# A change to a kernel

A Trainium2 kernel in Tile for eight cores. Each change is traced through the code before it is run; then its result is given, and at the end why.

## The inputs

From the reference program:

~~~python
kernel_name = 'mk_adaln_ffn_d1_seqx_r4_936328'
_drawn_inputs = setup_float32
def setup_float32(seed: int=0):
    np.random.seed(seed)
    _w = jnp.asarray
    def _rec_inputs():
        import jax
        import jax.numpy as jnp
        _rk = jax.random.key(0)
        x = -1.394e-06 + 0.9999 * jax.random.normal(jax.random.fold_in(_rk, 1), (16, 256, 512), jnp.float32)
        _lenS = 256 - jax.random.randint(jax.random.fold_in(_rk, 7), (16,), 0, max(1, 256 // 4) + 1, jnp.int32)
        _lenS2 = 256 - jax.random.randint(jax.random.fold_in(_rk, 8), (16,), 0, max(1, 256 // 4) + 1, jnp.int32)
        cond_2048 = -0.00499425 + 1.0058 * jax.random.normal(jax.random.fold_in(_rk, 11), (16, 512), jnp.float32)
        return (x, cond_2048)
    x, cond_2048 = _rec_inputs()
    def _L0_cond_setup():
        import jax, jax.numpy as jnp
        import numpy as np
        B, T, D = (16, 128, 512)
        key = jax.random.key(0)
        k0, k1, k2, k3 = jax.random.split(key, 4)
        scale = 1.0 / np.sqrt(D)
        return {'initial_state': jax.random.normal(k0, (B, D), jnp.float32), 'inputs': jax.random.normal(k1, (B, T, D), jnp.float32), 'W_ih': jax.random.normal(k2, (D, 3 * D), jnp.float32) * scale, 'W_hh': jax.random.normal(k3, (D, 3 * D), jnp.float32) * scale, 'b_ih': jnp.zeros((3 * D,), jnp.float32), 'b_hh': jnp.zeros((3 * D,), jnp.float32)}
    _L0_cond_all = _L0_cond_setup()
    _L0_cond_in = {k: v for k, v in _L0_cond_all.items() if k in ('W_ih', 'W_hh', 'b_ih', 'b_hh')}
    del _L0_cond_all
    def _L0_ffn_setup():
        import jax, jax.numpy as jnp
        import numpy as np
        TOP_K = 2
        key = jax.random.key(0)
        ks = jax.random.split(key, 5)
        B, T, D, E, H = (4, 512, 512, 8, 352)
        s = 1.0 / np.sqrt(D)
        sh = 1.0 / np.sqrt(H)
        return {'x': jax.random.normal(ks[0], (B, T, D), dtype=jnp.float32), 'Wg': jax.random.normal(ks[1], (E, D), dtype=jnp.float32) * s, 'W1': jax.random.normal(ks[2], (E, H, D), dtype=jnp.float32) * s, 'W2': jax.random.normal(ks[3], (E, H, D), dtype=jnp.float32) * s, 'W3': jax.random.normal(ks[4], (E, D, H), dtype=jnp.float32) * sh}
    _L0_ffn_all = _L0_ffn_setup()
    _L0_ffn_in = {k: v for k, v in _L0_ffn_all.items() if k in ('Wg', 'W1', 'W2', 'W3')}
    del _L0_ffn_all
    return {'x': x, 'cond_2048': cond_2048, 'L0_cond_W_ih': _L0_cond_in['W_ih'], 'L0_cond_W_hh': _L0_cond_in['W_hh'], 'L0_cond_b_ih': _L0_cond_in['b_ih'], 'L0_cond_b_hh': _L0_cond_in['b_hh'], 'L0_ffn_Wg': _L0_ffn_in['Wg'], 'L0_ffn_W1': _L0_ffn_in['W1'], 'L0_ffn_W2': _L0_ffn_in['W2'], 'L0_ffn_W3': _L0_ffn_in['W3']}
def setup_float32(seed=0):
    import zlib
    import numpy as np
    out = dict(_drawn_inputs(seed))
    spreads = {'L0_cond_b_ih': (0.0, 0.1), 'L0_cond_b_hh': (0.0, 0.323)}
    factors = {'cond_2048': 3.616}
    for name, (base, spread) in spreads.items():
        noise = np.random.default_rng([zlib.crc32(name.encode()), seed]).standard_normal(out[name].shape)
        drawn = base * np.exp(spread * noise) if base else spread * noise
        out[name] = jnp.asarray(drawn.astype(out[name].dtype))
    for name, factor in factors.items():
        out[name] = (out[name] * factor).astype(out[name].dtype)
    return out
def setup_inputs():
    return {k: jnp.asarray(v).astype(jnp.bfloat16) for k, v in setup_float32(0).items()}
~~~

## The kernel

This version passes the check below.

~~~python
import concourse.bass as bass
import concourse.tile as tile
from concourse import mybir
from concourse.masks import make_identity
ACT = mybir.ActivationFunctionType
OP = mybir.AluOpType
F32 = mybir.dt.float32
BF = mybir.dt.bfloat16
L = 8
C = 32
NB = 2
NC = NB * C
PASSES = 4
SGN = "aa"
TOL = 2.0 ** -14
def input_shard_spec():
    ax = ("core_a", "core_b", "hbm")
    return {"x": (ax, None, None), "cond_2048": (ax, None)}
def kernel(tc: tile.TileContext, ins: dict, outs: list) -> None:
    nc = tc.nc
    x, cond = ins["x"], ins["cond_2048"]
    wih, whh = ins["L0_cond_W_ih"], ins["L0_cond_W_hh"]
    bih, bhh = ins["L0_cond_b_ih"], ins["L0_cond_b_hh"]
    wg, w1, w2, w3 = ins["L0_ffn_Wg"], ins["L0_ffn_W1"], ins["L0_ffn_W2"], ins["L0_ffn_W3"]
    out = outs[0]
    NT = 22
    with tc.sbuf_pool(name="const", bufs=1) as cp, tc.sbuf_pool(name="work", bufs=2) as wp:
        w3g = tc.sbuf_pool(name="w3p", bufs=1)
        w3p = w3g.__enter__()
        stage = cp.tile([128, 128], BF, name="stage")
        nc.vector.memset(stage[:], 0.0)
        nc.scalar.dma_start(out=stage[0:8, :], in_=cond[:, :].rearrange("b (k p) -> (b k) p", p=128))
        nc.scalar.dma_start(out=stage[8:20, :], in_=bih[:].rearrange("(m p) -> m p", p=128))
        nc.scalar.dma_start(out=stage[20:32, :], in_=bhh[:].rearrange("(m p) -> m p", p=128))
        nc.scalar.dma_start(out=stage[32:64, :], in_=wg[:, :].rearrange("e (k p) -> (e k) p", p=128))
        xt = cp.tile([128, 4, 512], BF, name="xt")
        xf = x[:, :, :].rearrange("b t d -> (b t) d")
        for k in range(4):
            nc.sync.dma_start_transpose(out=xt[:, k, :], in_=xf[:, k * 128:(k + 1) * 128])
        wih_s = cp.tile([128, 4, 1536], BF, name="wih_s")
        whh_s = cp.tile([128, 4, 1536], BF, name="whh_s")
        last = None
        for k in range(4):
            nc.scalar.dma_start(out=wih_s[:, k, :], in_=wih[k * 128:(k + 1) * 128, :])
        for k in range(4):
            last = nc.scalar.dma_start(out=whh_s[:, k, :], in_=whh[k * 128:(k + 1) * 128, :])
        def late(i):
            tc.add_manual_dep(i.ins, last.ins.name, mybir.DependencyInfo(mybir.DependencyClass.Sync, mybir.DependencyReason.DATA), reason="recurrent weights first")
        w1t = cp.tile([128, 4, 2816], BF, name="w1t")
        w2t = cp.tile([128, 4, 2816], BF, name="w2t")
        w3t = cp.tile([128, NT, 512], BF, name="w3t")
        w1f = w1[:, :, :].rearrange("e h d -> (e h) d")
        w2f = w2[:, :, :].rearrange("e h d -> (e h) d")
        w1f = w1[:, :, :].rearrange("e h d -> (e h) d")
        w2f = w2[:, :, :].rearrange("e h d -> (e h) d")
        for k in range(4):
            late(nc.sync.dma_start_transpose(out=w1t[:, k, :], in_=w1f[:, k * 128:(k + 1) * 128]))
            late(nc.sync.dma_start_transpose(out=w2t[:, k, :], in_=w2f[:, k * 128:(k + 1) * 128]))
        w3n = []
        for k in range(4):
            t = w3p.tile([128, 8, 352], BF, name=f"w3n{k}")
            late(nc.sync.dma_start(out=t[:], in_=w3[:, k * 128:(k + 1) * 128, :].rearrange("e p h -> p e h")))
            w3n.append(t)
        for k in range(4):
            late(nc.sync.dma_start_transpose(out=w3t[:, :, k * 128:(k + 1) * 128],
                                        in_=w3n[k][:].rearrange("p e h -> p (e h)")))
        xres = cp.tile([128, 4, 512], BF, name="xres")
        xv = x[:, :, :].rearrange("b (c l) d -> (b c) l d", l=L)
        for lo in range(2):
            late(nc.sync.dma_start(out=xres[lo * 64:(lo + 1) * 64, :, :], in_=xv[:, lo:L:2, :]))
        ident = cp.tile([128, 128], BF, name="ident")
        make_identity(nc, ident[:])
        ones = cp.tile([128, 1], BF, name="ones")
        nc.vector.memset(ones[:], 1.0)
        iota8 = cp.tile([128, 8], F32, name="iota8")
        nc.gpsimd.iota(iota8[:], pattern=[[1, 8]], base=0, channel_multiplier=0,
                       allow_small_or_imprecise_dtypes=True)
        sel = cp.tile([128, 2816], BF, name="sel")
        nc.gpsimd.memset(sel[:], 1.0)
        nc.gpsimd.affine_select(out=sel[:], in_=sel[:], compare_op=OP.is_ge, fill=0.0, base=0,
                                pattern=[[1, 2816]], channel_multiplier=-352)
        nc.gpsimd.affine_select(out=sel[:], in_=sel[:], compare_op=OP.is_ge, fill=0.0, base=351,
                                pattern=[[-1, 2816]], channel_multiplier=352)
        hsx = [cp.tile([128, 4, NB, 34], BF, name=f"hsx{i}") for i in range(2)]
        for i in range(2):
            nc.vector.memset(hsx[i][:], 0.0)
        ha = cp.tile([128, 2, L, NC], BF, name="ha")
        hb = cp.tile([128, 2, L, NC], BF, name="hb")
        hh = [ha, hb]
        brz = cp.tile([128, 12], F32, name="brz")
        bhn = cp.tile([128, 4, NC], BF, name="bhn")
        wgt = cp.tile([128, 4, 8], BF, name="wgt")
        gi = cp.tile([128, 12, L, NC], BF, name="gi")
        with tc.psum_pool(name="ps0", bufs=1) as ps0, tc.psum_pool(name="ps1", bufs=4) as ps1:
            stp = ps0.tile([128, 128], BF, name="stp")
            nc.tensor.transpose(stp[:], stage[:], ident[:])
            nc.vector.tensor_copy(out=brz[:], in_=stp[:, 8:20])
            nc.vector.tensor_tensor(out=brz[:, 0:8], in0=brz[:, 0:8], in1=stp[:, 20:28], op=OP.add)
            for kt in range(4):
                nc.vector.tensor_copy(out=bhn[:, kt, :], in_=stp[:, 28 + kt:29 + kt].to_broadcast([128, NC]))
            nc.vector.tensor_copy(out=wgt[:], in_=stp[:, 32:64].rearrange("p (e k) -> p k e", k=4))
            for i in range(2):
                nc.vector.tensor_copy(out=hsx[i][:, :, :, 1], in_=stp[:, 0:8].rearrange("p (b k) -> p k b", k=4))
            for m in range(12):
                g = ps1.tile([128, 512], F32, name="g")
                for k in range(4):
                    nc.tensor.matmul(g[:], lhsT=wih_s[:, k, m * 128:(m + 1) * 128], rhs=xt[:, k, :],
                                     start=(k == 0), stop=(k == 3))
                src = g[:].rearrange("p (n l) -> p l n", l=L)
                if m % 2:
                    nc.vector.tensor_scalar(out=gi[:, m], in0=src, scalar1=brz[:, m:m + 1], scalar2=None, op0=OP.add)
                else:
                    nc.scalar.activation(out=gi[:, m], in_=src, func=ACT.Identity, bias=brz[:, m:m + 1])
        with tc.psum_pool(name="psg", bufs=1) as pg:
            def one_pass(prev, cur):
                for l in range(L):
                    with tc.manual_schedule(engines={mybir.EngineType.PE, mybir.EngineType.Activation, mybir.EngineType.DVE}):
                        step(prev, cur, l)
            def step(prev, cur, l):
                def hk(k):
                    if l == 0:
                        return prev[:, k, :, 1:33]
                    return hh[k // 2][:, k % 2, l - 1, :]
                def hold(X):
                    if l == 0:
                        return prev[:, 2 * X:2 * X + 2, :, 1:33]
                    return hh[X][:, :, l - 1, :].rearrange("p k (b c) -> p k b c", b=NB)
                ps = {}
                def inject(gname, X):
                    m0 = {"r": 0, "z": 4, "n": 8}[gname]
                    t = pg.tile([128, 2, NC], F32, name=f"p{gname}{X}")
                    ps[gname, X] = t
                    src = bhn[:, 2 * X:2 * X + 2, :] if gname == "n" else gi[:, m0 + 2 * X:m0 + 2 * X + 2, l, :]
                    nc.tensor.matmul(t[:], lhsT=ident[:], rhs=src, start=True, stop=False, skip_group_check=True)
                def mm(gname, X, ks):
                    m0 = {"r": 0, "z": 4, "n": 8}[gname] + 2 * X
                    for mi in range(2):
                        for k in ks:
                            nc.tensor.matmul(ps[gname, X][:, mi, :],
                                             lhsT=whh_s[:, k, (m0 + mi) * 128:(m0 + mi + 1) * 128],
                                             rhs=hk(k), start=False, stop=False, skip_group_check=True)
                KA, KB, KK = (0, 1), (2, 3), (0, 1, 2, 3)
                inject("r", 0)
                inject("n", 0)
                inject("r", 1)
                inject("z", 1)
                inject("z", 0)
                mm("r", 1, KA)
                mm("r", 0, KA)
                mm("n", 0, KA)
                mm("z", 0, KA)
                mm("r", 0, KB)
                mm("z", 0, KB)
                mm("n", 0, KB)
                mm("r", 1, KB)
                inject("n", 1)
                mm("n", 1, KA)
                mm("n", 1, KB)
                mm("z", 1, KB)
                mm("z", 1, KA)
                T = {}
                for X in range(2):
                    for nm in ("r", "z", "zc", "u", "n", "v", "w"):
                        T[nm, X] = wp.tile([128, 2, NC], BF, name=f"{nm}{X}")
                def sig(g, X, scale=1.0, dst=None):
                    nc.scalar.activation(out=T[dst or g, X][:], in_=ps[g, X][:], func=ACT.Sigmoid, scale=scale)
                def tanh(X):
                    nc.scalar.activation(out=T["n", X][:], in_=T["u", X][:], func=ACT.Tanh)
                def f4(a):
                    return a.rearrange("p k (b c) -> p k b c", b=NB)
                def umul(X):
                    nc.vector.tensor_tensor(out=T["u", X][:], in0=ps["n", X][:], in1=T["r", X][:], op=OP.mult)
                def uadd(X):
                    nc.vector.tensor_tensor(out=T["u", X][:], in0=T["u", X][:], in1=gi[:, 8 + 2 * X:10 + 2 * X, l, :], op=OP.add)
                def vmul(X):
                    nc.vector.tensor_tensor(out=f4(T["v", X][:]), in0=f4(T["z", X][:]), in1=hold(X), op=OP.mult)
                def wmul(X):
                    if SGN[X] == "s":
                        nc.vector.scalar_tensor_tensor(out=T["w", X][:], in0=T["z", X][:], scalar=1.0, in1=T["n", X][:],
                                                       op0=OP.subtract, op1=OP.mult)
                        return
                    nc.vector.tensor_tensor(out=T["w", X][:], in0=T["zc", X][:], in1=T["n", X][:], op=OP.mult)
                def hadd(X):
                    hop = OP.subtract if SGN[X] == "s" else OP.add
                    if l < L - 1:
                        nc.vector.tensor_tensor(out=hh[X][:, :, l, :], in0=T["v", X][:], in1=T["w", X][:], op=hop)
                    else:
                        nc.vector.tensor_tensor(out=cur[:, 2 * X:2 * X + 2, :, 2:34], in0=f4(T["v", X][:]),
                                                in1=f4(T["w", X][:]), op=hop)
                sig("r", 0)
                sig("r", 1)
                sig("z", 0)
                sig("z", 0, -1.0, "zc")
                umul(0)
                uadd(0)
                umul(1)
                vmul(0)
                uadd(1)
                tanh(0)
                sig("z", 1)
                sig("z", 1, -1.0, "zc")
                tanh(1)
                wmul(0)
                hadd(0)
                vmul(1)
                wmul(1)
                hadd(1)
            for p in range(PASSES):
                one_pass(hsx[(p + 1) % 2], hsx[p % 2])
            e0, e1 = hsx[0][:, :, :, 2:33], hsx[1][:, :, :, 2:33]
            d = wp.tile([128, 4, NB, 31], F32, name="d")
            q = wp.tile([128, 4, NB, 31], F32, name="q")
            qb = wp.tile([128, 4, NB, 31], BF, name="qb")
            nc.vector.tensor_tensor(out=d[:], in0=e1, in1=e0, op=OP.subtract)
            for k in range(4):
                nc.vector.scalar_tensor_tensor(out=q[:, k], in0=e1[:, k], scalar=-TOL, in1=e1[:, k], op0=OP.mult, op1=OP.mult)
            nc.vector.tensor_tensor(out=d[:], in0=d[:], in1=d[:], op=OP.mult)
            nc.vector.tensor_tensor(out=qb[:], in0=d[:], in1=q[:], op=OP.add)
            chk = pg.tile([1, NB, 31], F32, name="chk")
            for k in range(4):
                nc.tensor.matmul(chk[:], lhsT=ones[:], rhs=qb[:, k], start=(k == 0), stop=(k == 3))
            cm = wp.tile([1, 1], F32, name="cm")
            ci = wp.tile([1, 1], mybir.dt.int32, name="ci")
            nc.vector.tensor_reduce(out=cm[:], in_=chk[:], axis=mybir.AxisListType.XY, op=OP.max)
            nc.vector.tensor_scalar(out=cm[:], in0=cm[:], scalar1=0.0, scalar2=None, op0=OP.is_le)
            nc.vector.tensor_scalar(out=ci[:], in0=cm[:], scalar1=-1.0, scalar2=1.0, op0=OP.mult, op1=OP.add)
            flag = nc.values_load(ci[:], min_val=0, max_val=1)
            with tc.If(flag > 0):
                with tc.For_i(0, (C - PASSES) // 2, 1):
                    one_pass(hsx[1], hsx[0])
                    one_pass(hsx[0], hsx[1])
        for X in range(2):
            nc.vector.tensor_copy(out=hh[X][:, :, L - 1, :].rearrange("p k (b c) -> p k b c", b=NB),
                                  in_=hsx[1][:, 2 * X:2 * X + 2, :, 2:34])
        def hs(k):
            return hh[k // 2][:, k % 2].rearrange("p l n -> p (l n)")
        wt = cp.tile([128, 512], BF, name="wt")
        nc.gpsimd.memset(wt[:], 0.0)
        with tc.psum_pool(name="psr", bufs=1) as pr:
            sc = pr.tile([128, 4, 8], F32, name="sc")
            for j in range(4):
                for k in range(4):
                    nc.tensor.matmul(sc[:, j, :], lhsT=hs(k)[:, j * 128:(j + 1) * 128], rhs=wgt[:, k, :],
                                     start=(k == 0), stop=(k == 3), skip_group_check=True)
            scs = wp.tile([128, 4, 8], F32, name="scs")
            nc.vector.tensor_copy(out=scs[:], in_=sc[:])
            mx = wp.tile([128, 4, 8], F32, name="mx")
            ix = wp.tile([128, 4, 8], mybir.dt.uint32, name="ix")
            ixf = wp.tile([128, 4, 8], F32, name="ixf")
            for j in range(4):
                nc.vector.max(out=mx[:, j, :], in_=scs[:, j, :])
                nc.vector.max_index(out=ix[:, j, :], in_max=mx[:, j, :], in_values=scs[:, j, :])
            nc.vector.tensor_copy(out=ixf[:], in_=ix[:])
            dm = wp.tile([128, 4], F32, name="dm")
            pr1 = wp.tile([128, 4], F32, name="pr1")
            pr2 = wp.tile([128, 4], F32, name="pr2")
            nc.vector.tensor_tensor(out=dm[:], in0=mx[:, :, 0], in1=mx[:, :, 1], op=OP.subtract)
            nc.scalar.activation(out=pr1[:], in_=dm[:], func=ACT.Sigmoid)
            nc.scalar.activation(out=pr2[:], in_=dm[:], func=ACT.Sigmoid, scale=-1.0)
            wa = wp.tile([128, 4, 8], F32, name="wa")
            wb = wp.tile([128, 4, 8], F32, name="wb")
            for j in range(4):
                nc.vector.tensor_scalar(out=wa[:, j, :], in0=iota8[:], scalar1=ixf[:, j, 0:1], scalar2=pr1[:, j:j + 1],
                                        op0=OP.is_equal, op1=OP.mult)
                nc.vector.tensor_scalar(out=wb[:, j, :], in0=iota8[:], scalar1=ixf[:, j, 1:2], scalar2=pr2[:, j:j + 1],
                                        op0=OP.is_equal, op1=OP.mult)
            wc = wp.tile([128, 4, 8], BF, name="wc")
            nc.vector.tensor_tensor(out=wc[:], in0=wa[:], in1=wb[:], op=OP.add)
            wtp = pr.tile([8, 4, 128], BF, name="wtp")
            for j in range(4):
                nc.tensor.transpose(wtp[:, j, :], wc[:, j, :], ident[:])
            nc.vector.tensor_copy(out=wt[0:8, :], in_=wtp[:].rearrange("e j t -> e (j t)"))
        w3g.__exit__(None, None, None)
        evg = tc.sbuf_pool(name="evp", bufs=1, reuse_waits="tile")
        evp = evg.__enter__()
        ob = cp.tile([128, 4, 512], BF, name="ob")
        every = evp.tile([128, 8, 4, 512], BF, name="every")
        with tc.psum_pool(name="pe1", bufs=2) as p1, tc.psum_pool(name="pe2", bufs=1) as p2:
            gs = []
            for j in range(NT):
                pa = p1.tile([128, 512], F32, name="pa")
                pb = p1.tile([128, 512], F32, name="pb")
                pw = p2.tile([128, 512], F32, name="pw")
                sl = slice(j * 128, (j + 1) * 128)
                for k in range(4):
                    nc.tensor.matmul(pa[:], lhsT=w1t[:, k, sl], rhs=hs(k), start=(k == 0), stop=(k == 3))
                for k in range(4):
                    nc.tensor.matmul(pb[:], lhsT=w2t[:, k, sl], rhs=hs(k), start=(k == 0), stop=(k == 3))
                nc.tensor.matmul(pw[:], lhsT=sel[:, sl], rhs=wt[:], start=True, stop=True)
                s = wp.tile([128, 512], BF, name="s")
                nc.scalar.activation(out=s[:], in_=pa[:], func=ACT.Silu)
                g = cp.tile([128, 512], BF, name=f"g{j}")
                gs.append(g)
                nc.vector.tensor_tensor(out=s[:], in0=s[:], in1=pb[:], op=OP.mult)
                nc.vector.tensor_tensor(out=g[:], in0=s[:], in1=pw[:], op=OP.mult)
            for j in range(4):
                y = p2.tile([128, 512], F32, name=f"y{j % 2}")
                for t in range(NT):
                    nc.tensor.matmul(y[:], lhsT=gs[t][:, j * 128:(j + 1) * 128], rhs=w3t[:, t, :],
                                     start=(t == 0), stop=(t == NT - 1))
                nc.vector.tensor_tensor(out=ob[:, j, :], in0=y[:], in1=xres[:, j, :], op=OP.add)
            with tc.collective(replica_groups=[list(range(8))], shared_outs=[every[:]], sems=1) as cc:
                (recv,) = cc.sems
                cc.remote_dma_broadcast_einops(every[:], ob[:], remote_sem=recv, repeat="R p j f -> S p R j f")
                cc.wait_inc(recv, 16, acquire=[every[:]])
            ov = out[:, :, :].rearrange("(r b) (c l) d -> r (b c) l d", r=8, l=L)
            for r in range(8):
                for lo in range(2):
                    eng = nc.sync if lo == 0 else nc.scalar
                    eng.dma_start(out=ov[r, :, lo:L:2, :], in_=every[lo * 64:(lo + 1) * 64, r, :, :])
        evg.__exit__(None, None, None)
~~~

## The check

Each version is built for the chip and then run in the instruction-level simulator with its race detector on. The run must end, and the outputs must be finite and agree with the reference within bounds. A version can fail by a data race, a semaphore race, a deadlock, NaN or inf, wrong values, a read of memory that it has not written, or a refusal by the build. The simulator fills memory that was never written with NaN and refuses most reads of bytes that still belong to an earlier tile. Tile gives a tile its slot at its first write; tiles of one tag take their slots in the order in which the code first writes them, while other ready work may be reordered; a deadlock over slots is found when the kernel is built.

## Change 1, to the kernel above

~~~diff
--- before.py
+++ after.py
@@ -12,6 +12,7 @@
 NC = NB * C
 PASSES = 4
 SGN = "aa"
+CAP = 256
 TOL = 2.0 ** -14
 def input_shard_spec():
     ax = ("core_a", "core_b", "hbm")
@@ -23,9 +24,9 @@
     bih, bhh = ins["L0_cond_b_ih"], ins["L0_cond_b_hh"]
     wg, w1, w2, w3 = ins["L0_ffn_Wg"], ins["L0_ffn_W1"], ins["L0_ffn_W2"], ins["L0_ffn_W3"]
     out = outs[0]
-    NT = 22
+    NT = 24
     with tc.sbuf_pool(name="const", bufs=1) as cp, tc.sbuf_pool(name="work", bufs=2) as wp:
-        w3g = tc.sbuf_pool(name="w3p", bufs=1)
+        w3g = tc.sbuf_pool(name="gru", bufs=1)
         w3p = w3g.__enter__()
         stage = cp.tile([128, 128], BF, name="stage")
         nc.vector.memset(stage[:], 0.0)
@@ -33,12 +34,12 @@
         nc.scalar.dma_start(out=stage[8:20, :], in_=bih[:].rearrange("(m p) -> m p", p=128))
         nc.scalar.dma_start(out=stage[20:32, :], in_=bhh[:].rearrange("(m p) -> m p", p=128))
         nc.scalar.dma_start(out=stage[32:64, :], in_=wg[:, :].rearrange("e (k p) -> (e k) p", p=128))
-        xt = cp.tile([128, 4, 512], BF, name="xt")
+        xt = w3p.tile([128, 4, 512], BF, name="xt")
         xf = x[:, :, :].rearrange("b t d -> (b t) d")
         for k in range(4):
             nc.sync.dma_start_transpose(out=xt[:, k, :], in_=xf[:, k * 128:(k + 1) * 128])
-        wih_s = cp.tile([128, 4, 1536], BF, name="wih_s")
-        whh_s = cp.tile([128, 4, 1536], BF, name="whh_s")
+        wih_s = w3p.tile([128, 4, 1536], BF, name="wih_s")
+        whh_s = w3p.tile([128, 4, 1536], BF, name="whh_s")
         last = None
         for k in range(4):
             nc.scalar.dma_start(out=wih_s[:, k, :], in_=wih[k * 128:(k + 1) * 128, :])
@@ -46,20 +47,23 @@
             last = nc.scalar.dma_start(out=whh_s[:, k, :], in_=whh[k * 128:(k + 1) * 128, :])
         def late(i):
             tc.add_manual_dep(i.ins, last.ins.name, mybir.DependencyInfo(mybir.DependencyClass.Sync, mybir.DependencyReason.DATA), reason="recurrent weights first")
-        w1t = cp.tile([128, 4, 2816], BF, name="w1t")
-        w2t = cp.tile([128, 4, 2816], BF, name="w2t")
+        w1t = cp.tile([128, 4, 2848], BF, name="w1t")
+        w2t = cp.tile([128, 4, 2848], BF, name="w2t")
+        nc.gpsimd.memset(w1t[:, :, 2816:2848], 0.0)
+        nc.gpsimd.memset(w2t[:, :, 2816:2848], 0.0)
         w3t = cp.tile([128, NT, 512], BF, name="w3t")
         w1f = w1[:, :, :].rearrange("e h d -> (e h) d")
         w2f = w2[:, :, :].rearrange("e h d -> (e h) d")
         w1f = w1[:, :, :].rearrange("e h d -> (e h) d")
         w2f = w2[:, :, :].rearrange("e h d -> (e h) d")
         for k in range(4):
-            late(nc.sync.dma_start_transpose(out=w1t[:, k, :], in_=w1f[:, k * 128:(k + 1) * 128]))
-            late(nc.sync.dma_start_transpose(out=w2t[:, k, :], in_=w2f[:, k * 128:(k + 1) * 128]))
+            late(nc.sync.dma_start_transpose(out=w1t[:, k, 0:2816], in_=w1f[:, k * 128:(k + 1) * 128]))
+            late(nc.sync.dma_start_transpose(out=w2t[:, k, 0:2816], in_=w2f[:, k * 128:(k + 1) * 128]))
         w3n = []
         for k in range(4):
-            t = w3p.tile([128, 8, 352], BF, name=f"w3n{k}")
-            late(nc.sync.dma_start(out=t[:], in_=w3[:, k * 128:(k + 1) * 128, :].rearrange("e p h -> p e h")))
+            t = w3p.tile([128, 8, 384], BF, name=f"w3n{k}")
+            nc.gpsimd.memset(t[:, :, 352:384], 0.0)
+            late(nc.sync.dma_start(out=t[:, :, 0:352], in_=w3[:, k * 128:(k + 1) * 128, :].rearrange("e p h -> p e h")))
             w3n.append(t)
         for k in range(4):
             late(nc.sync.dma_start_transpose(out=w3t[:, :, k * 128:(k + 1) * 128],
@@ -75,12 +79,36 @@
         iota8 = cp.tile([128, 8], F32, name="iota8")
         nc.gpsimd.iota(iota8[:], pattern=[[1, 8]], base=0, channel_multiplier=0,
                        allow_small_or_imprecise_dtypes=True)
-        sel = cp.tile([128, 2816], BF, name="sel")
-        nc.gpsimd.memset(sel[:], 1.0)
-        nc.gpsimd.affine_select(out=sel[:], in_=sel[:], compare_op=OP.is_ge, fill=0.0, base=0,
-                                pattern=[[1, 2816]], channel_multiplier=-352)
-        nc.gpsimd.affine_select(out=sel[:], in_=sel[:], compare_op=OP.is_ge, fill=0.0, base=351,
-                                pattern=[[-1, 2816]], channel_multiplier=352)
+        iota8e = cp.tile([128, 8], F32, name="iota8e")
+        nc.gpsimd.iota(iota8e[:], pattern=[[CAP, 8]], base=0, channel_multiplier=0,
+                       allow_small_or_imprecise_dtypes=True)
+        iotac = cp.tile([128, CAP], BF, name="iotac")
+        nc.gpsimd.iota(iotac[:], pattern=[[1, CAP]], base=0, channel_multiplier=0,
+                       allow_small_or_imprecise_dtypes=True)
+        allone = cp.tile([128, 128], BF, name="allone")
+        nc.gpsimd.memset(allone[:], 1.0)
+        before = cp.tile([128, 128], BF, name="before")
+        nc.gpsimd.affine_select(out=before[:], in_=allone[:], compare_op=OP.is_gt, fill=0.0, base=0,
+                                pattern=[[1, 128]], channel_multiplier=-1)
+        pcol = cp.tile([128, 8], F32, name="pcol")
+        nc.gpsimd.memset(pcol[:], 1.0)
+        nc.gpsimd.affine_select(out=pcol[:], in_=pcol[:], compare_op=OP.is_ge, fill=0.0, base=0,
+                                pattern=[[-16, 8]], channel_multiplier=1)
+        nc.gpsimd.affine_select(out=pcol[:], in_=pcol[:], compare_op=OP.is_ge, fill=0.0, base=15,
+                                pattern=[[16, 8]], channel_multiplier=-1)
+        mod16 = cp.tile([128, 8, 16], F32, name="mod16")
+        prow = cp.tile([128, 8, 16], F32, name="prow")
+        nc.gpsimd.iota(mod16[:], pattern=[[0, 8], [1, 16]], base=0, channel_multiplier=0,
+                       allow_small_or_imprecise_dtypes=True)
+        pmod = cp.tile([128, 1], F32, name="pmod")
+        nc.gpsimd.iota(pmod[:], pattern=[[0, 1]], base=0, channel_multiplier=1,
+                       allow_small_or_imprecise_dtypes=True)
+        pdiv = cp.tile([128, 8], F32, name="pdiv")
+        psum16 = cp.tile([128, 1], F32, name="psum16")
+        nc.vector.tensor_tensor(out=pdiv[:], in0=pcol[:], in1=iota8[:], op=OP.mult)
+        nc.vector.tensor_reduce(out=psum16[:], in_=pdiv[:], axis=mybir.AxisListType.X, op=OP.add)
+        nc.vector.scalar_tensor_tensor(out=pmod[:], in0=psum16[:], scalar=-16.0, in1=pmod[:], op0=OP.mult, op1=OP.add)
+        nc.vector.tensor_scalar(out=prow[:], in0=mod16[:], scalar1=pmod[:], scalar2=None, op0=OP.is_equal)
         hsx = [cp.tile([128, 4, NB, 34], BF, name=f"hsx{i}") for i in range(2)]
         for i in range(2):
             nc.vector.memset(hsx[i][:], 0.0)
@@ -90,7 +118,7 @@
         brz = cp.tile([128, 12], F32, name="brz")
         bhn = cp.tile([128, 4, NC], BF, name="bhn")
         wgt = cp.tile([128, 4, 8], BF, name="wgt")
-        gi = cp.tile([128, 12, L, NC], BF, name="gi")
+        gi = w3p.tile([128, 12, L, NC], BF, name="gi")
         with tc.psum_pool(name="ps0", bufs=1) as ps0, tc.psum_pool(name="ps1", bufs=4) as ps1:
             stp = ps0.tile([128, 128], BF, name="stp")
             nc.tensor.transpose(stp[:], stage[:], ident[:])
@@ -234,71 +262,173 @@
                                   in_=hsx[1][:, 2 * X:2 * X + 2, :, 2:34])
         def hs(k):
             return hh[k // 2][:, k % 2].rearrange("p l n -> p (l n)")
-        wt = cp.tile([128, 512], BF, name="wt")
-        nc.gpsimd.memset(wt[:], 0.0)
-        with tc.psum_pool(name="psr", bufs=1) as pr:
-            sc = pr.tile([128, 4, 8], F32, name="sc")
+        w3g.__exit__(None, None, None)
+        evg = tc.sbuf_pool(name="moe", bufs=1, reuse_waits="tile")
+        evp = evg.__enter__()
+        wq = tc.sbuf_pool(name="moew", bufs=3, reuse_waits="tile")
+        mp = wq.__enter__()
+        yv = [evp.tile([128, 8 * CAP, 4], BF, name=f"yv{i}") for i in range(2)]
+        every = evp.tile([128, 8, 4, 512], BF, name="every")
+        htok = evp.tile([128, 4, 512], BF, name="htok")
+        ob = evp.tile([128, 4, 512], BF, name="ob")
+        rk = evp.tile([128, 4, 8], F32, name="rk")
+        pr = evp.tile([128, 2, 4], F32, name="pr")
+        cidx = evp.tile([128, 4, 2, 8], mybir.dt.uint16, name="cidx")
+        cnt = evp.tile([1, 16], mybir.dt.int32, name="cnt")
+        with tc.psum_pool(name="psr", bufs=1) as pp, tc.psum_pool(name="pst", bufs=2) as pt:
+            sc = pp.tile([128, 4, 8], F32, name="sc")
             for j in range(4):
                 for k in range(4):
                     nc.tensor.matmul(sc[:, j, :], lhsT=hs(k)[:, j * 128:(j + 1) * 128], rhs=wgt[:, k, :],
                                      start=(k == 0), stop=(k == 3), skip_group_check=True)
             scs = wp.tile([128, 4, 8], F32, name="scs")
             nc.vector.tensor_copy(out=scs[:], in_=sc[:])
+            for j in range(4):
+                ht = pt.tile([128, 512], BF, name="ht")
+                for k in range(4):
+                    nc.tensor.transpose(ht[:, k * 128:(k + 1) * 128], hs(k)[:, j * 128:(j + 1) * 128], ident[:])
+                nc.scalar.copy(out=htok[:, j, :], in_=ht[:])
             mx = wp.tile([128, 4, 8], F32, name="mx")
             ix = wp.tile([128, 4, 8], mybir.dt.uint32, name="ix")
-            ixf = wp.tile([128, 4, 8], F32, name="ixf")
+            ixf = wp.tile([128, 2, 4], F32, name="ixf")
             for j in range(4):
                 nc.vector.max(out=mx[:, j, :], in_=scs[:, j, :])
                 nc.vector.max_index(out=ix[:, j, :], in_max=mx[:, j, :], in_values=scs[:, j, :])
-            nc.vector.tensor_copy(out=ixf[:], in_=ix[:])
+            nc.vector.tensor_copy(out=ixf[:], in_=ix[:, :, 0:2].rearrange("p j c -> p c j"))
+            oc = wp.tile([128, 2, 4, 8], F32, name="oc")
+            for c in range(2):
+                nc.vector.tensor_tensor(out=oc[:, c], in0=ixf[:, c, :].unsqueeze(2).to_broadcast([128, 4, 8]),
+                                        in1=iota8[:].unsqueeze(1).to_broadcast([128, 4, 8]), op=OP.is_equal)
+            oo = wp.tile([128, 4, 8], BF, name="oo")
+            nc.vector.tensor_tensor(out=oo[:], in0=oc[:, 0], in1=oc[:, 1], op=OP.add)
+            rp = pp.tile([128, 4, 8], F32, name="rp")
+            nc.tensor.matmul(rp[:], lhsT=before[:], rhs=oo[:], start=True, stop=False, skip_group_check=True)
+            nc.tensor.matmul(rp[:, 1:4:2, :], lhsT=allone[:], rhs=oo[:, 0:4:2, :], start=False, stop=True, skip_group_check=True)
+            np_ = pp.tile([1, 2, 8], F32, name="np")
+            for q in range(2):
+                nc.tensor.matmul(np_[:], lhsT=ones[:], rhs=oo[:, q:4:2, :], start=(q == 0), stop=(q == 1))
+            nc.vector.tensor_scalar(out=cnt[:], in0=np_[:].rearrange("p a e -> p (a e)"), scalar1=1.0, scalar2=None, op0=OP.max)
+            om = wp.tile([128, 4, 8], F32, name="om")
+            nc.vector.tensor_scalar(out=om[:], in0=rp[:], scalar1=1.0, scalar2=None, op0=OP.add)
+            nc.vector.tensor_tensor(out=om[:], in0=om[:], in1=oo[:], op=OP.mult)
+            nc.vector.tensor_scalar(out=rk[:], in0=om[:], scalar1=-1.0, scalar2=None, op0=OP.add)
             dm = wp.tile([128, 4], F32, name="dm")
-            pr1 = wp.tile([128, 4], F32, name="pr1")
-            pr2 = wp.tile([128, 4], F32, name="pr2")
             nc.vector.tensor_tensor(out=dm[:], in0=mx[:, :, 0], in1=mx[:, :, 1], op=OP.subtract)
-            nc.scalar.activation(out=pr1[:], in_=dm[:], func=ACT.Sigmoid)
-            nc.scalar.activation(out=pr2[:], in_=dm[:], func=ACT.Sigmoid, scale=-1.0)
-            wa = wp.tile([128, 4, 8], F32, name="wa")
-            wb = wp.tile([128, 4, 8], F32, name="wb")
-            for j in range(4):
-                nc.vector.tensor_scalar(out=wa[:, j, :], in0=iota8[:], scalar1=ixf[:, j, 0:1], scalar2=pr1[:, j:j + 1],
-                                        op0=OP.is_equal, op1=OP.mult)
-                nc.vector.tensor_scalar(out=wb[:, j, :], in0=iota8[:], scalar1=ixf[:, j, 1:2], scalar2=pr2[:, j:j + 1],
-                                        op0=OP.is_equal, op1=OP.mult)
-            wc = wp.tile([128, 4, 8], BF, name="wc")
-            nc.vector.tensor_tensor(out=wc[:], in0=wa[:], in1=wb[:], op=OP.add)
-            wtp = pr.tile([8, 4, 128], BF, name="wtp")
-            for j in range(4):
-                nc.tensor.transpose(wtp[:, j, :], wc[:, j, :], ident[:])
-            nc.vector.tensor_copy(out=wt[0:8, :], in_=wtp[:].rearrange("e j t -> e (j t)"))
-        w3g.__exit__(None, None, None)
-        evg = tc.sbuf_pool(name="evp", bufs=1, reuse_waits="tile")
-        evp = evg.__enter__()
-        ob = cp.tile([128, 4, 512], BF, name="ob")
-        every = evp.tile([128, 8, 4, 512], BF, name="every")
-        with tc.psum_pool(name="pe1", bufs=2) as p1, tc.psum_pool(name="pe2", bufs=1) as p2:
-            gs = []
-            for j in range(NT):
-                pa = p1.tile([128, 512], F32, name="pa")
-                pb = p1.tile([128, 512], F32, name="pb")
-                pw = p2.tile([128, 512], F32, name="pw")
-                sl = slice(j * 128, (j + 1) * 128)
-                for k in range(4):
-                    nc.tensor.matmul(pa[:], lhsT=w1t[:, k, sl], rhs=hs(k), start=(k == 0), stop=(k == 3))
-                for k in range(4):
-                    nc.tensor.matmul(pb[:], lhsT=w2t[:, k, sl], rhs=hs(k), start=(k == 0), stop=(k == 3))
-                nc.tensor.matmul(pw[:], lhsT=sel[:, sl], rhs=wt[:], start=True, stop=True)
-                s = wp.tile([128, 512], BF, name="s")
-                nc.scalar.activation(out=s[:], in_=pa[:], func=ACT.Silu)
-                g = cp.tile([128, 512], BF, name=f"g{j}")
-                gs.append(g)
-                nc.vector.tensor_tensor(out=s[:], in0=s[:], in1=pb[:], op=OP.mult)
-                nc.vector.tensor_tensor(out=g[:], in0=s[:], in1=pw[:], op=OP.mult)
-            for j in range(4):
-                y = p2.tile([128, 512], F32, name=f"y{j % 2}")
-                for t in range(NT):
-                    nc.tensor.matmul(y[:], lhsT=gs[t][:, j * 128:(j + 1) * 128], rhs=w3t[:, t, :],
-                                     start=(t == 0), stop=(t == NT - 1))
-                nc.vector.tensor_tensor(out=ob[:, j, :], in0=y[:], in1=xres[:, j, :], op=OP.add)
+            nc.scalar.activation(out=pr[:, 0, :], in_=dm[:], func=ACT.Sigmoid)
+            nc.scalar.activation(out=pr[:, 1, :], in_=dm[:], func=ACT.Sigmoid, scale=-1.0)
+            sl = wp.tile([128, 2, 4, 8], F32, name="sl")
+            nc.vector.tensor_tensor(out=om[:], in0=rp[:], in1=iota8e[:].unsqueeze(1).to_broadcast([128, 4, 8]), op=OP.add)
+            for c in range(2):
+                nc.vector.tensor_tensor(out=sl[:, c], in0=om[:], in1=oc[:, c], op=OP.mult)
+            so = wp.tile([128, 4, 2], F32, name="so")
+            nc.vector.tensor_reduce(out=so[:].rearrange("p j c -> p c j"), in_=sl[:], axis=mybir.AxisListType.X, op=OP.add)
+            sb = wp.tile([128, 8, 8], F32, name="sb")
+            nc.vector.scalar_tensor_tensor(out=sb[:], in0=so[:].rearrange("p j c -> p (j c)").unsqueeze(2).to_broadcast([128, 8, 8]),
+                                           scalar=2.0, in1=pcol[:].unsqueeze(1).to_broadcast([128, 8, 8]),
+                                           op0=OP.mult, op1=OP.mult)
+            cp_ = pp.tile([128, 64], F32, name="cp")
+            nc.tensor.matmul(cp_[:], lhsT=prow[:].rearrange("p a b -> p (a b)"), rhs=sb[:].rearrange("p a b -> p (a b)"),
+                             start=True, stop=True)
+            nc.vector.tensor_copy(out=cidx[:].rearrange("p j c s -> p (j c s)"), in_=cp_[:])
+        why = "a count of at most CAP tokens, at least one after the max with 1"
+        _, cv = nc.values_load_multi_w_load_instructions(
+            cnt[0:1, :], engines=[mybir.EngineType.PE, mybir.EngineType.Activation], min_val=1, max_val=CAP,
+            skip_runtime_bounds_check_because=why)
+        pn = [nc.tensor.shape_register(i) for i in range(16)]
+        an = [nc.scalar.shape_register(i) for i in range(8)]
+        a2 = [nc.scalar.shape_register(8 + i) for i in range(8)]
+        ay = [nc.scalar.shape_register(16 + i) for i in range(8)]
+        for i in range(0, 16, 4):
+            nc.tensor.move_shape(pn[i:i + 4], [[(1, cv[i + q])] for q in range(4)])
+        s_all = [evp.tile([128, CAP], BF, name=f"s{i}") for i in range(3)]
+        for t in s_all:
+            nc.gpsimd.memset(t[:], 0.0)
+        HT = ((0, 128), (128, 128), (256, 128))
+        with tc.psum_pool(name="pg2", bufs=2) as pgp, tc.psum_pool(name="pab", bufs=3) as pab, \
+                tc.psum_pool(name="py", bufs=2) as pyp, tc.psum_pool(name="ptt", bufs=1) as ptp:
+            hg, gs = {}, {}
+            def shapes(hf):
+                for i in range(0, 8, 2):
+                    c = [cv[hf * 8 + i + q] for q in range(2)]
+                    nc.scalar.move_shape(an[i:i + 2], [[(1, v)] for v in c])
+                    nc.scalar.move_shape(a2[i:i + 2], [[(1, v), (CAP, 2)] for v in c])
+                    nc.scalar.move_shape(ay[i:i + 2], [[(4, v), (1, 2)] for v in c])
+            def gather(i):
+                hf, e = divmod(i, 8)
+                oh = mp.tile([128, 2, CAP], BF, name="oh")
+                for q in range(2):
+                    nc.vector.tensor_scalar(out=oh[:, q, :], in0=iotac[:], scalar1=rk[:, 2 * hf + q, e:e + 1],
+                                            scalar2=None, op0=OP.is_equal)
+                hg[i] = mp.tile([128, 4, CAP], BF, name="hg")
+                for m2 in range(2):
+                    g = pgp.tile([128, 2, CAP], F32, name="g")
+                    for mi in range(2):
+                        m = 2 * m2 + mi
+                        for q in range(2):
+                            nc.tensor.matmul(g[:, mi, :].shape_from_register(pn[i]),
+                                             lhsT=htok[:, 2 * hf + q, m * 128:(m + 1) * 128],
+                                             rhs=oh[:, q, :].shape_from_register(pn[i]),
+                                             start=(q == 0), stop=(q == 1), skip_group_check=True)
+                    nc.scalar.activation(out=hg[i][:, 2 * m2:2 * m2 + 2, :].shape_from_register(a2[e]),
+                                         in_=g[:].shape_from_register(a2[e]), func=ACT.Copy)
+            def up(i):
+                hf, e = divmod(i, 8)
+                gs[i] = mp.tile([128, 3, CAP], BF, name="gs")
+                for t, (h0, hn) in enumerate(HT):
+                    ab = pab.tile([128, 2, CAP], F32, name="ab")
+                    for w, wt in enumerate((w1t, w2t)):
+                        for k in range(4):
+                            nc.tensor.matmul(ab[0:hn, w, :].shape_from_register(pn[i]),
+                                             lhsT=wt[:, k, e * 352 + h0:e * 352 + h0 + hn],
+                                             rhs=hg[i][:, k, :].shape_from_register(pn[i]),
+                                             start=(k == 0), stop=(k == 3), skip_group_check=True)
+                    st = s_all[t]
+                    nc.scalar.activation(out=st[0:hn, :].shape_from_register(an[e]),
+                                         in_=ab[0:hn, 0, :].shape_from_register(an[e]), func=ACT.Silu)
+                    nc.vector.tensor_tensor(out=gs[i][0:hn, t, :], in0=ab[0:hn, 1, :], in1=st[0:hn, :], op=OP.mult)
+            def down(i):
+                hf, e = divmod(i, 8)
+                for m2 in range(2):
+                    y = pyp.tile([128, 2, CAP], F32, name="y")
+                    for mi in range(2):
+                        m = 2 * m2 + mi
+                        for t, (h0, hn) in enumerate(HT):
+                            nc.tensor.matmul(y[:, mi, :].shape_from_register(pn[i]),
+                                             lhsT=w3t[0:hn, e * 3 + t, m * 128:(m + 1) * 128],
+                                             rhs=gs[i][0:hn, t, :].shape_from_register(pn[i]),
+                                             start=(t == 0), stop=(t == 2), skip_group_check=True)
+                    nc.scalar.activation(
+                        out=yv[hf][:, e * CAP:(e + 1) * CAP, 2 * m2:2 * m2 + 2].rearrange("p s k -> p k s").shape_from_register(ay[e]),
+                        in_=y[:].shape_from_register(a2[e]), func=ACT.Copy)
+            def combine(hf):
+                src = yv[hf][:].bitcast(F32)
+                for q in range(2):
+                    j = 2 * hf + q
+                    tt = ptp.tile([128, 2, 512], BF, name="tt")
+                    for c in range(2):
+                        gt = mp.tile([128, 128, 4], BF, name="gt")
+                        nc.gpsimd.indirect_copy(out=gt[:].bitcast(F32), data=src, idxs=cidx[:, j, c, :], i_know_this_is_slow=True)
+                        for k in range(4):
+                            nc.tensor.transpose(tt[:, c, k * 128:(k + 1) * 128], gt[:, :, k], ident[:])
+                    a0 = mp.tile([128, 512], BF, name="a0")
+                    nc.scalar.activation(out=a0[:], in_=tt[:, 0, :], func=ACT.Copy, scale=pr[:, 0, j:j + 1])
+                    nc.vector.tensor_tensor(out=a0[:], in0=a0[:], in1=xres[:, j, :], op=OP.add)
+                    nc.vector.scalar_tensor_tensor(out=ob[:, j, :], in0=tt[:, 1, :], scalar=pr[:, 1, j:j + 1], in1=a0[:],
+                                                   op0=OP.mult, op1=OP.add)
+            shapes(0)
+            gather(0)
+            for i in range(17):
+                if i == 8:
+                    shapes(1)
+                if i + 1 < 16:
+                    gather(i + 1)
+                if i < 16:
+                    up(i)
+                if i >= 1:
+                    down(i - 1)
+                if i == 9:
+                    combine(0)
+            combine(1)
             with tc.collective(replica_groups=[list(range(8))], shared_outs=[every[:]], sems=1) as cc:
                 (recv,) = cc.sems
                 cc.remote_dma_broadcast_einops(every[:], ob[:], remote_sem=recv, repeat="R p j f -> S p R j f")
@@ -308,4 +438,5 @@
                 for lo in range(2):
                     eng = nc.sync if lo == 0 else nc.scalar
                     eng.dma_start(out=ov[r, :, lo:L:2, :], in_=every[lo * 64:(lo + 1) * 64, r, :, :])
+        wq.__exit__(None, None, None)
         evg.__exit__(None, None, None)
~~~

### Trace

1. The diff in order.
 - `CAP = 256`; `NT` goes 22 to 24, and `w3t` becomes [128, 24, 512].
 - Pool "gru" now holds `xt`, `wih_s`, `whh_s`, `gi` and `w3n*`.
 - `w1t`/`w2t` widen to 2848 columns with a memset tail; `w3n` is padded to 384 per expert.
 - `sel` is removed; `iota8e`, `iotac`, `allone`, `before`, `pcol`, `prow` and `pmod` are added.
 - "gru" closes earlier; pools "moe" (bufs=1) and "moew" (bufs=3) open.
 - Routing now makes ranks `rk`, counts `cnt` and indices `cidx`; `htok` is the transposed hidden state.
 - Counts are loaded to registers and shape registers are set on PE and Activation.
 - The FFN becomes `gather`, `up`, `down` and `combine` over 16 (half, expert) pairs; PSUM pools are pg2, pab, py and ptt.
 - The collective and output stay, with `ob` now in "moe".

2. Weight padding. The last expert reads columns 7*352+256 to 7*352+384 = 2848, exactly the new width; 2816:2848 is memset and 0:2816 comes from the DMA transposes. For other experts the last 32 rows belong to the next expert, but `nc.gpsimd.memset(t[:, :, 352:384], 0.0)` makes the matching `w3t` rows zero. 8*384 = 3072 = 24*128, which matches `w3t`. Finite values times zero: closed.

3. Space. Per partition, const is about 83 KB: `w1t` and `w2t` 45,568 bytes, `w3t` 24,576, `xres` 4,096, `ha`/`hb` 4,096, and small tiles. "gru" is 4,096 + 24,576 + 24,576 + 12,288 = 65,536. "moe" is about 75 KB (`yv` 32,768, `every` 32,768, `htok` and `ob` 8,192, `s_all` 1,536). "moew" is 3*(1,024+2,048+1,536+1,024+1,024) = 19,968. With work at about 15 KB the peak is near 193 KB, well under the 208 KB in the Trainium skill's "SBUF — State Buffer". PSUM: psr has `sc`, `rp`, `np`, `cp` (4) plus pst 2; later 2+3+2+1 = 8 banks. It fits.

4. Constants. `iota8` is written before `pdiv` reads it. `pcol` keeps p-16b in 0..15, `psum16` is p//16, `pmod` is p mod 16. `before` writes all of its tile from `allone`. Each name is written before its first read.

5. Ranks. `rp` opens with a full matmul, `start=True`; the second adds only to `rp[:, 1:4:2, :]`. Thus j=1 gets j=0's totals and j=3 gets j=2's. Counts use `oo[:, q:4:2, :]`, giving (half, expert), at most 256 and at least 1. Does a second `start=True` for another column range in the same bank harm the first? In `g`, `ab` and `y` each group is finished before the next opens, so its bits are no longer needed. Closed.

6. Gather, first trip i=0. Matmuls write `g[:, mi, :].shape_from_register(pn[0])`, so cv[0] columns of each 256. The Activation copy reads and writes with `a2[0]` = [(1, cv[0]), (256, 2)]. Widths agree, since `shapes(0)` ran just before. `hg[0]` holds cv[0] columns per k, and `up(0)` streams the same number through `pn[0]`. Closed for this trip.

7. Up, first trip i=0, t=0. Writers of `ab`: `nc.tensor.matmul(ab[0:hn, w, :].shape_from_register(pn[i]), ...)`, cv[0] columns in each half. The Silu writes cv[0] columns of `st`; the remainder is zero from the memset. Then Vector runs `nc.vector.tensor_tensor(out=gs[i][0:hn, t, :], in0=ab[0:hn, 1, :], in1=st[0:hn, :], op=OP.mult)`. This instruction has no shape register: it reads all 256 columns of `ab`'s second half.

8. Who writes columns cv[0]..255 of `ab[:, 1]`? There are 1024 choices (512 tokens, top 2) spread over 8 experts and two halves: 512 per half, 64 per pair on average. A pair reaches 256 only if every token of the half picks that expert. With cv[0] near 64, some 190 columns have no writer under the name `ab`. No memset of `ab` appears; only `s_all` is cleared. Could an earlier use of the slot help? For t=0 of i=0 it is pab's first tile, so the bank is either fresh or last belonged to an earlier pool (`gi` projection, gates or routing). The zero in `st` makes the intended product harmless for finite data, and `down` reads only cv[0] columns of `gs`. But the read itself is still of bytes this tile never wrote, which the check refuses. This does not close; it is met on every schedule, as `up(0)` always follows this width.

9. The shape registers across the halves. At i=7 the body runs `gather(8)`, which has hf=1, e=0 and uses `a2[0]`; `shapes(1)` only runs at i=8. So the matmul fills cv[8] columns while the copy moves cv[0]. If cv[8] > cv[0], `hg[8]` lacks columns that `up(8)` streams; if smaller, the copy reads `g` beyond its writes. Then at i=8 `shapes(1)` precedes `down(7)`, so its copy takes `a2[7]` and `ay[7]` with cv[15], not cv[7]. Equal counts would hide this, which is unlikely with data-dependent counts. A second fault: stale or missing columns, or wrong values.

10. Combine. `indirect_copy` on GpSimd reads `yv` (SBUF, fp32 view, 2048 items) at `cidx`; the slot rank+256e doubled, for 2-word items. Does the doubling match a `[128, 8*CAP, 4]` BF tile bitcast to F32, shape [.., 2]? Each slot is two words, so it is consistent. The indices name ranks below the counts, so written slots, except after the fault in step 9. It never touches PSUM. The exact index rule of that instruction is not given by the Trainium skill.

11. Reuse of "gru" space: the output of `yv` and `every` falls on bytes of `whh_s` and `gi`, last read in the recurrence; the new pool has `reuse_waits="tile"` and Tile orders the release. The collective still acquires `every`, and `ob` is written for all four j before it. Nothing further.

12. Weighing. The certain and earliest fault is the Vector read in `up(0)` of PSUM columns past the count, unwritten or left by an earlier tile. The half-switch mismatch in step 9 comes later and would fail as a stale read or wrong values. If the simulator passed stale finite PSUM there, step 9's stale read would likely be next. The forecast is a failure by a read of memory that was not written.

Verdict before the run: it reads memory that it has not written, or goes out of bounds (chance of passing: 6 in 100).

### Result

The version read memory that it had not written, or went out of bounds.

~~~text
concourse.bass_interp.WorkerFailure: Worker process crashed during simulation: 1 (exit code 1), 2 (exit code 1), 3 (exit code 1), 4 (exit code 1), 5 (exit code 1), 6 (exit code 1), 7 (exit code 1), 8 (exit code 1)
Worker 1 raised RuntimeError: Attempt to read data for psum tensor ab_5177 (id: 315) accessed memory that's potentially conflicting with
- g_281 (line 133, id: 13)
(The other workers' errors are in this exception's `raised`, and on stderr.)
~~~

## Trying a fix

Steps 7 and 8 found it: `ab_5177` is the tile whose columns past the count Vector reads, and `g_281` from line 133, the `gi` projection, still owns them. Whole `yv` operands repeat the slip. Step 9's register switch would next misread `g`; both are mended.

~~~diff
--- before.py
+++ after.py
@@ -342,12 +342,15 @@
             nc.tensor.move_shape(pn[i:i + 4], [[(1, cv[i + q])] for q in range(4)])
         s_all = [evp.tile([128, CAP], BF, name=f"s{i}") for i in range(3)]
-        for t in s_all:
+        for t in s_all + yv:
             nc.gpsimd.memset(t[:], 0.0)
         HT = ((0, 128), (128, 128), (256, 128))
-        with tc.psum_pool(name="pg2", bufs=2) as pgp, tc.psum_pool(name="pab", bufs=3) as pab, \
+        with tc.psum_pool(name="pg2", bufs=2) as pgp, tc.psum_pool(name="pab", bufs=1) as pab, \
                 tc.psum_pool(name="py", bufs=2) as pyp, tc.psum_pool(name="ptt", bufs=1) as ptp:
             hg, gs = {}, {}
-            def shapes(hf):
-                for i in range(0, 8, 2):
+            ab_all = [pab.tile([128, 2, CAP], F32, name=f"ab{i}") for i in range(3)]
+            for t in ab_all:
+                nc.vector.memset(t[:], 0.0)
+            def shapes(hf, lo, hi):
+                for i in range(lo, hi, 2):
                     c = [cv[hf * 8 + i + q] for q in range(2)]
                     nc.scalar.move_shape(an[i:i + 2], [[(1, v)] for v in c])
@@ -376,5 +379,5 @@
                 gs[i] = mp.tile([128, 3, CAP], BF, name="gs")
                 for t, (h0, hn) in enumerate(HT):
-                    ab = pab.tile([128, 2, CAP], F32, name="ab")
+                    ab = ab_all[t]
                     for w, wt in enumerate((w1t, w2t)):
                         for k in range(4):
@@ -416,9 +419,11 @@
                     nc.vector.scalar_tensor_tensor(out=ob[:, j, :], in0=tt[:, 1, :], scalar=pr[:, 1, j:j + 1], in1=a0[:],
                                                    op0=OP.mult, op1=OP.add)
-            shapes(0)
+            shapes(0, 0, 8)
             gather(0)
             for i in range(17):
-                if i == 8:
-                    shapes(1)
+                if i == 7:
+                    shapes(1, 0, 6)
+                if i == 9:
+                    shapes(1, 6, 8)
                 if i + 1 < 16:
                     gather(i + 1)
~~~

Three persistent `ab` tiles are cleared once, so Vector's full read meets zeros or finite older products, which `down` never streams. PSUM stays at 8 banks. `yv` is wholly written before `indirect_copy`. Registers 0 to 5 change after `down(5)` and before `gather(8)`, 6 and 7 after `down(7)` and before `gather(14)`. The remaining risks are whether the scheduler orders register moves with their uses, and the index rule of the copy. Chance of passing: 66 in 100.

The patched version passed the check.

The run confirms the patched version as a whole, which was not run on a chip; no run tested the `yv` memset or the register moves alone. The patch cures the refused read and keeps the change. Clearing both halves of `ab_all` is more than the second-half read needs, and writes to `yv` now wait for its memset. "Step 9's register switch would next misread `g`" holds only where cv[0] exceeds cv[8]; where it is smaller, `hg[8]` lacks columns.

## Why change 1 failed

The rule comes from the stated check: most reads of bytes that still belong to an earlier tile are refused, this Vector read among them, whatever is later done with the values. Before the change, each `pb` was written and read at the full 512 columns, which protected the Vector read.

The second fault, read from the code, has its own rule: a shape register may change only after the last use at the old count and before the first at the new one.

A chip would likely not be harmed by the Vector read: the stale columns multiply into `gs` columns at or beyond cv[i], and `down` streams only cv[i] columns through `pn[i]`. For that read, the memset of `ab_all` therefore only satisfies the check; the read stays at full width. The register switch would alter values where a copy takes too small a count: cv[0] below cv[8] leaves `hg[8]` short, and cv[15] below cv[7] leaves the `yv` slots of `down(7)` short. Too large a count only moves extra columns, which no later instruction uses for a result. No run shows either on a chip.

The trace in hindsight. Steps 7 and 8 decided it: a full-width read against a register-width write. The result settles step 8's doubt about who owns the columns: an earlier pool's tile.

Step 3's "the peak is near 193 KB" is a rough sum; the simulation was reached, so space was no obstacle.

Step 9's second fault stands in the code. The patched version lacks it, since `shapes(1, 0, 6)` runs at i=7 and `shapes(1, 6, 8)` at i=9; no run shows its effect alone.

Step 10 left the `indirect_copy` index rule open, so its claim that only written slots are read rests on an unverified rule: `yv` had no memset, and the whole of `src` is passed. The failing run stopped at `ab` and does not test this. The patched version clears `yv` first, so its pass does not show whether that memset was needed.

To carry over. When a change narrows the writes of a tile by a runtime count, check every later reader of that tile for the same narrowing, or for an earlier write, under that tile, of the other bytes it reads.
